# A change to a kernel

A Trainium2 kernel in raw Bass. Each change is traced through the code before it is run; then its result is given, and at the end why.

## The inputs

From the reference program:

~~~python
kernel_name = 'mk_prb_d1_jaxref_r4_e2324d'
_drawn_inputs = setup_inputs
def setup_inputs(seed: int=0):
    np.random.seed(seed)
    _w = jnp.asarray
    def _L0_attn_setup():
        import jax, jax.numpy as jnp
        import numpy as np
        import math
        N_HEADS = 16
        DIM = 256
        B, S = (2, 512)
        def _split_heads(x, n_heads):
            b, s, d = x.shape
            dh = d // n_heads
            return x.reshape(b, s, n_heads, dh).transpose(0, 2, 1, 3)
        key = jax.random.key(seed)
        ks = jax.random.split(key, 9)
        std = 0.02
        inp = {'query': jax.random.normal(ks[0], (B, S, DIM), dtype=jnp.float32), 'mask': jnp.ones((B, S), dtype=jnp.int64), 'q_w': jax.random.normal(ks[1], (DIM, DIM), dtype=jnp.float32) * std, 'q_b': jnp.zeros((DIM,), dtype=jnp.float32), 'k_w': jax.random.normal(ks[2], (DIM, DIM), dtype=jnp.float32) * std, 'k_b': jnp.zeros((DIM,), dtype=jnp.float32), 'v_w': jax.random.normal(ks[3], (DIM, DIM), dtype=jnp.float32) * std, 'v_b': jnp.zeros((DIM,), dtype=jnp.float32), 'out_w': jax.random.normal(ks[4], (DIM, DIM), dtype=jnp.float32) * std, 'out_b': jnp.zeros((DIM,), dtype=jnp.float32)}
        return inp
    _L0_attn_in = _L0_attn_setup()
    def _L0_ffn_setup():
        import jax, jax.numpy as jnp
        import numpy as np
        FP8_MAX = 448.0
        def quant_fp8(x):
            amax = jnp.max(jnp.abs(x)).astype(jnp.float32)
            scale = jnp.minimum(FP8_MAX / jnp.maximum(amax, 1e-12), FP8_MAX)
            x_fp8 = jnp.clip(x * scale, -FP8_MAX, FP8_MAX).astype(jnp.float8_e4m3fn)
            return (x_fp8, 1.0 / scale)
        key = jax.random.key(seed)
        k1, k2, k3 = jax.random.split(key, 3)
        B, S, IN, OUT = (4, 2048, 256, 256)
        input = jax.random.normal(k1, (B, S, IN), dtype=jnp.float32)
        bound = 1.0 / np.sqrt(IN)
        weight = jax.random.uniform(k2, (OUT, IN), dtype=jnp.float32, minval=-bound, maxval=bound)
        bias = jax.random.uniform(k3, (OUT,), dtype=jnp.float32, minval=-bound, maxval=bound)
        return {'input': input, 'weight': weight, 'bias': bias}
    _L0_ffn_in = _L0_ffn_setup()
    _d = {'L0_attn_query': _L0_attn_in['query'], 'L0_attn_mask': _L0_attn_in['mask'], 'L0_attn_q_w': _L0_attn_in['q_w'], 'L0_attn_q_b': _L0_attn_in['q_b'], 'L0_attn_k_w': _L0_attn_in['k_w'], 'L0_attn_k_b': _L0_attn_in['k_b'], 'L0_attn_v_w': _L0_attn_in['v_w'], 'L0_attn_v_b': _L0_attn_in['v_b'], 'L0_attn_out_w': _L0_attn_in['out_w'], 'L0_attn_out_b': _L0_attn_in['out_b'], 'L0_ffn_weight': _L0_ffn_in['weight'], 'L0_ffn_bias': _L0_ffn_in['bias']}
    _x0 = _d['L0_attn_query']
    _d['L0_attn_query'] = jax.random.normal(jax.random.fold_in(jax.random.key(seed), 1), (1, 4096, 256), dtype=_x0.dtype)
    del _x0
    return _d
def setup_inputs(seed=0):
    import zlib
    import numpy as np
    out = dict(_drawn_inputs(seed))
    spreads = {'L0_attn_q_b': (0.0, 0.8),
     'L0_attn_k_b': (0.0, 0.8),
     'L0_attn_v_b': (0.0, 0.316),
     'L0_attn_out_b': (0.0, 0.1)}
    factors = {'L0_attn_q_w': 8.0, 'L0_attn_k_w': 8.0, 'L0_attn_v_w': 8.0}
    for name, (base, spread) in spreads.items():
        noise = np.random.default_rng([zlib.crc32(name.encode()), seed]).standard_normal(out[name].shape)
        drawn = base * np.exp(spread * noise) if base else spread * noise
        out[name] = jnp.asarray(drawn.astype(out[name].dtype))
    for name, factor in factors.items():
        out[name] = (out[name] * factor).astype(out[name].dtype)
    return out
~~~

## The kernel

This version passes the check below. Parts that the changes do not touch are left out, as marked.

~~~python
from contextlib import ExitStack
import concourse.bass as bass
from concourse import mybir
ALU = mybir.AluOpType
ACT = mybir.ActivationFunctionType
AX = mybir.AxisListType
F32 = mybir.dt.float32
BF16 = mybir.dt.bfloat16
I32 = mybir.dt.int32
P = 128
HEADS = 16
EPS = 1e-5
FP8_MAX = 448.0
FP8_MIN_NORMAL = 2.0 ** -6
ROUND_TO_3_BITS = 1.5 * 2.0 ** 20
EXPONENT_BITS = 0x7F800000
PARTS = 3
TERMS = 6
OVERFLOW_MARGIN = 2.0 ** 10
HEADROOM = 16.0
LEAD = 3
EARLY = 2
WIDE = 2
BUFS = 3
RING = 12
VCOLS = 32
def program(nc, x, wq, bq, wk, bk, wv, bv, wo, bo, wf, bf, out):
    _, S, D = x.shape
    DH = D // HEADS
    KD = D // P
    NT = S // P
    CHUNK = 512
    CT = CHUNK // P
    NCH = S // CHUNK
    QB = 4
    UQ = QB * CHUNK
    UNITS = S // UQ
    KT = S // P
    STEPS = UNITS * KT
    UT = UQ // P
    KROWS = TERMS * DH
    STACK = KROWS + PARTS
    UT4 = QB * KT
    UE = -(-UT4 // WIDE)
    HT, HE = UNITS * UT4, UNITS * UE
    AK = 64
    SCALE = float(DH) ** -0.5
    NH1 = HEADS + 1
    assert (KD, UNITS, DH, TERMS * DH, RING % WIDE) == (2, 2, 16, 96, 0)
    q_dram = nc.dram_tensor("q_parts", [PARTS, NH1 * DH, S], BF16, kind="Internal").ap()
    k_dram = nc.dram_tensor("k_parts", [PARTS, NH1 * DH, S], BF16, kind="Internal").ap()
    xnT_dram = nc.dram_tensor("xnT_copy", [P, KD, S], F32, kind="Internal").ap()
    with ExitStack() as ctx:
        def sb(name, shape, dt=F32):
            return ctx.enter_context(nc.sbuf_tensor(name, shape, dt))
        def sem(name):
            return ctx.enter_context(nc.semaphore(name))
        x_all = sb("x_all", [P, NT, D])
        xn_all = sb("xn_all", [P, NT, D])
# ... lines 60 to 73 left out
        amax = sb("amax", [P, 2, 8])
        amax_all = sb("amax_all", [P, 2])
# ... lines 76 to 82 left out
        xnc = [probs[:, i * CT * D:(i + 1) * CT * D].rearrange("p (t d) -> p t d", t=CT) for i in range(2)]
        xnTc = [probs[:, (2 + i) * CT * D:(3 + i) * CT * D].rearrange("p (k c) -> p k c", k=KD) for i in range(2)]
        xnT_again = [probs[:, i * CT * D:(i + 1) * CT * D].rearrange("p (k c) -> p k c", k=KD) for i in range(4)]
        mcol = sb("mcol", [P, UT])
        mpart = sb("mpart", [P, S // CHUNK])
# ... lines 88 to 101 left out
        w8T = sb("w8T", [P, KD, D], BF16)
        cx = xnc[0]
        ctxT = xnTc[0]
        y_sb = [parts[i][:, 0, :] for i in range(2)]
        res = rest
        o_out = [qt[0], qt[1]]
        banks = ctx.enter_context(nc.psum_tensor("banks", [P, 8, CHUNK], F32))
        acc = banks[:, 6, :]
        misc = banks[:, 7, :]
        x_in = [sem("x_in_first"), sem("x_in_rest")]
        w_in = {n: sem(f"w_in_{n}") for n in "qkvof"}
        bias_in = sem("bias_in")
        consts = sem("consts")
        ln_chain = sem("ln_chain")
        var_ready = sem("var_ready")
        root_ready = sem("root_ready")
        xn_ready = sem("xn_ready")
        amax_ready = sem("amax_ready")
        amax_shared = sem("amax_shared")
        xnc_ready = sem("xnc_ready")
        turned = sem("turned")
        xT_ready = sem("xT_ready")
        xT_saved = [sem(f"xT_saved{i}") for i in range(2)]
        xT_back = [sem(f"xT_back{i}") for i in range(4)]
        qk_done = sem("qk_done")
        hi_done = sem("hi_done")
        rest_done = sem("rest_done")
        mid_done = sem("mid_done")
        lo_done = sem("lo_done")
        parts_saved = [sem(f"parts_saved{i}") for i in range(4)]
        v_mm = sem("v_mm")
        v_done = sem("v_done")
        flag_ok = sem("flag_ok")
# ... lines 135 to 169 left out
        REST_0, LO_0, SAVED_0, V_0 = 4, 4, 16, 4
        SAVES = 32 * 4 + 16 * 4
# ... lines 172 to 175 left out
        FIRST_MAX = {4: (0,), 5: (1,), 6: (2, 3)}
        def term(o, par):
            return 2 + 2 * par + o, parts[2 * par + o]
        def saved_before(cc, second_half):
            if second_half:
                return cc * 16 + (SAVED_0 + 32 * 4)
            return cc * 32 + SAVED_0
        def exp_of(tile):
            u, r = divmod(tile, UT4)
            return u * UE + r // WIDE, r % WIDE, min(WIDE, UT4 - r // WIDE * WIDE)
        def banks_user(e):
            return BUFS if e >= BUFS else e + HE - ((HE - 1 - e) // BUFS * BUFS + e)
        def ring_user(tile):
            u, r = divmod(tile, UT4)
            r -= RING
            if r < 0:
                u, r = u - 1, r + RING
                r += (UT4 - 1 - r) // RING * RING
            return u * KT + r // QB
# ... lines 195 to 199 left out
        def _(sp):
            wn = {"q": wq, "k": wk, "v": wv, "o": wo, "f": wf}
            def load_w(n):
                sp.dma_start(w_sb[n][:, :, :], wn[n].rearrange("(k p) n -> p k n", p=P)).then_inc(w_in[n], 16)
            def load_x(t0, t1, s):
                sp.dma_start(x_all[:, t0:t1, :], x_v[:, t0:t1, :]).then_inc(s, 16)
# ... lines 206 to 211 left out
            for i, b in enumerate((bq, bk)):
                sp.dma_start(qk_bias[:, i, :], b.rearrange("(k p) -> p k", p=P),
                             allow_slow_non_contiguous=True).then_inc(bias_in, 16)
            for i in range(2):
                sp.dma_start(bv_sb[:, i, :], bv.partition_broadcast(P)).then_inc(bias_in, 16)
# ... lines 217 to 220 left out
            for t, b in ((bo_sb, bo), (bf_sb, bf)):
                for i in range(2):
                    sp.dma_start(t[:, i, :], b.partition_broadcast(P)).then_inc(bias_in, 16)
            for s, n in ((rest_done, REST_0), (lo_done, LO_0), (v_done, V_0),
                         (y_done, 2), (res_done, 2), (out_ready, 2),
                         (out_saved[0], OUT_0), (out_saved[1], OUT_0), (c_turned, 1),
                         (xT_saved[0], SAVED_0), (xT_saved[1], SAVED_0)):
                sp.sem_inc(s, n)
            for i in range(4):
                sp.sem_inc(parts_saved[i], SAVED_0)
            for c in (first, second):
                sp.sem_inc(c.exp_done, EXP_0)
                sp.sem_inc(c.pv_done, PV_0)
                sp.sem_inc(c.acc_free, ACC_0)
            def save_parts(n, cc, par, half):
                cols = bass.ds(n * CHUNK, CHUNK)
                for o in range(2):
                    dram = (q_dram, k_dram)[o]
                    if o or half:
                        sp.wait_ge(lo_done, n * 2 + (LO_0 + o + 1 + half * 2 * NCH))
                    buf = parts[2 * par + o]
                    sp.dma_start(dram[:, half * P:(half + 1) * P, cols].rearrange("a r c -> r a c"),
                                 buf[:, :, :]).then_inc(parts_saved[2 * par + o], 16)
                    if half == 0:
                        sp.dma_start(dram[:, HEADS * DH:NH1 * DH, cols].rearrange("a r c -> r a c"),
                                     buf[0:DH, :, :]).then_inc(parts_saved[2 * par + o], 16)
            with sp.Fori(0, NCH // 2) as cc:
                for par in range(2):
                    n = cc * 2 + par
                    sp.wait_ge(lo_done, n * 2 + (LO_0 + 1))
                    sp.dma_start(xnT_dram[:, :, bass.ds(n * CHUNK, CHUNK)], xnTc[par][:, :, :]
                                 ).then_inc(xT_saved[par], 16)
                    save_parts(n, cc, par, 0)
            def load_xT(n):
                sp.dma_start(xnT_again[n % 4][:, :, :], xnT_dram[:, :, n * CHUNK:(n + 1) * CHUNK]
                             ).then_inc(xT_back[n % 4], 16)
            for n in range(4):
                sp.wait_ge(xT_saved[n % 2], SAVED_0 + 16 * (NCH // 2))
                if n < 2:
                    sp.wait_ge(turned, 2 * (NCH - 1 + n))
                else:
                    sp.wait_ge(v_mm, 2 * (NCH - 1 + n - 2))
                load_xT(n)
            for i in range(4):
                sp.wait_ge(parts_saved[i], SAVED_0 + 32 * 4)
            def load_q(c, head, u):
                rows, cols = bass.ds(head * DH, DH), slice(u * UQ, (u + 1) * UQ)
                at = 0
                for a in (3, 2, 1):
                    for i in range(a):
                        sp.dma_start(q_st[at:at + DH, cols], q_dram[i, rows, cols]).then_inc(c.q_in[u], 16)
                        at += DH
            def load_k(c, head, half):
                rows, cols = bass.ds(head * DH, DH), slice(half * (S // 2), (half + 1) * (S // 2))
                for at, i in enumerate((0, 0, 0, 1, 1, 2)):
                    sp.dma_start(k_st[at * DH:(at + 1) * DH, cols], k_dram[i, rows, cols]).then_inc(c.k_in[half], 16)
            def load_rows(c, u, count):
                sp.wait_ge(c.row_ready, count)
                for i in range(PARTS):
                    sp.dma_start(q_st[KROWS + i:KROWS + i + 1, u * UQ:(u + 1) * UQ]
                                 .rearrange("o (t c) -> o t c", c=P),
                                 neg_row[i * UT:(i + 1) * UT, :]).then_inc(c.row_in[u], 16)
            def load_first_head(c):
                for u in range(2):
                    load_k(c, 0, u)
                    load_q(c, 0, u)
            load_first_head(first)
            for n in range(NCH):
                if n + 4 < NCH:
                    sp.wait_ge(qk_done, 2 * (NCH + n + 1))
                    load_xT(n + 4)
                if n == NCH - 1:
                    load_rows(first, 0, 1)
                save_parts(n, n // 2, n % 2, 1)
            for i in range(4):
                sp.wait_ge(parts_saved[i], SAVED_0 + SAVES)
            def attend(c):
                if c.full:
                    load_first_head(c)
                    load_rows(c, 0, 1)
                with sp.Fori(0, HEADS) as h:
                    nxt = sp.snap(h + 1)
                    if not c.full:
                        sp.wait_ge(xq_used, h + 1)
                        half_cols = xnT_dram.rearrange("p k s -> p (k s)")
                        sp.dma_start(xq, half_cols[:, bass.ds(h * CHUNK, CHUNK)]).then_inc(xq_in, 16)
                    load_rows(c, 1, h * 2 + 2)
                    sp.wait_ge(c.st_done, h * HE + UE)
                    load_q(c, nxt, 0)
                    sp.wait_ge(c.st_done, h * HE + (exp_of(UT4 + UT4 // 2 - 1)[0] + 1))
                    load_k(c, nxt, 0)
                    if not c.full:
                        load_rows(c, 0, h * 2 + 3)
                    sp.wait_ge(c.st_done, h * HE + HE)
                    load_k(c, nxt, 1)
                    load_q(c, nxt, 1)
                    if c.full:
                        load_rows(c, 0, h * 2 + 3)
                for u in range(2):
                    sp.wait_ge(c.q_in[u], 16 * TERMS * NH1)
                    sp.wait_ge(c.k_in[u], 16 * TERMS * NH1)
# ... lines 322 to 324 left out
            with sp.If(ok < P):
                attend(second)
                sp.wait_ge(pass2_end, 3)
            with sp.Fori(0, NT // 4) as g:
                for b in range(2):
                    sp.wait_ge(out_ready, g * 2 + (b + 1 + 2))
                    sp.dma_start(out_v[:, bass.ds(g * 4 + 2 * b, 2), :],
                                 o_out[b][:, :].rearrange("p (t d) -> p t d", t=2)).then_inc(out_saved[b], 16)
            for b in range(2):
                sp.wait_ge(out_saved[b], OUT_0 + 16 * (NT // 4))
        @block.gpsimd
        def _(pool):
            count = [0]
            def constant(ins):
                count[0] += 1
                ins.then_inc(consts, 1)
                pool.wait_ge(consts, count[0])
            constant(pool.memset(ident[:, :], 0.0))
# ... lines 343 to 347 left out
            constant(pool.memset(k_st[KROWS:STACK, :], 1.0))
            constant(pool.memset(ones[:, :], 1.0))
            constant(pool.memset(zeros[:, :], 0.0))
            constant(pool.memset(neg[:, :, :], 0.0))
            def stage_chunk(n, par):
                pool.tensor_copy(xnc[par][:, :, :], xn_all[:, bass.ds(n * CT, CT), :]).then_inc(xnc_ready, 1)
            def low(n, par):
                for o in range(2):
                    pool.wait_ge(mid_done, n * 2 + (o + 1))
                    buf = term(o, par)[1]
                    pool.tensor_tensor(buf[:, 2, :], rest[o][:, :], buf[:, 1, :], ALU.subtract).then_inc(lo_done, 1)
            pool.wait_ge(xn_ready, 1)
            for par in range(2):
                stage_chunk(par, par)
            with pool.Fori(0, NCH // 2 - 1) as cc:
                for par in range(2):
                    n = cc * 2 + par
                    pool.wait_ge(turned, n * 2 + 2)
                    pool.wait_ge(xn_ready, cc + 2)
                    stage_chunk(n + 2, par)
                    low(n, par)
            for par in range(2):
                low(NCH - 2 + par, par)
            RMAX = bass.bass_isa.ReduceOp.max
            pool.wait_ge(amax_ready, 1)
            pool.partition_all_reduce(amax_all[:, :], amax[:, :, 7], P, RMAX).then_inc(amax_shared, 1)
            with pool.Fori(0, NCH // 2) as cc:
                for par in range(2):
                    low(cc * 2 + (NCH + par), par)
            pool.wait_ge(v_done, V_0 + 2 * NCH)
            def attend(c):
                with pool.Fori(0, HEADS) as h:
                    for half in range(2):
                        pool.wait_ge(c.pv_done, h * STEPS + (PV_0 - STEPS) + KT + (half + 1) * (KT // 2))
                        rows = slice(half * (KT // 2), (half + 1) * (KT // 2))
                        pool.tensor_copy(v_st[:, rows, 0:DH], v_all[:, rows, bass.ds(h * DH, DH)]
                                         ).then_inc(c.v_in[half], 1)
            attend(first)
            pool.wait_ge(flag_ready, 1)
            ok = pool.value_load(flag[0:1, 0:1], min_val=0, max_val=P)
            with pool.If(ok < P):
                attend(second)
                pool.wait_ge(pass2_end, 3)
            with pool.Fori(0, NT // 4) as g:
                pool.wait_ge(c_turned, g + 1)
                pool.tensor_copy(cx[:, :, :], ctx_all[:, bass.ds(g * 4, 4), :]).then_inc(cx_ready, 1)
        @block.scalar
        def _(act):
            def root(g):
                act.wait_ge(var_ready, g + 1)
                act.activation(ln[:, 1, :], ln[:, 0, :], ACT.Sqrt).then_inc(root_ready, 1)
            def copy_turned(n, par, save_count):
                for k in range(KD):
                    act.wait_ge(turned, n * 2 + (k + 1))
                    if k == 0:
                        act.wait_ge(xT_saved[par], save_count)
                    act.activation(xnTc[par][:, k, :], banks[:, k, :], ACT.Copy).then_inc(xT_ready, 1)
            def high(n, cc, par, o, half):
                bank, buf = term(o, par)
                act.wait_ge(parts_saved[2 * par + o], saved_before(cc, half))
                act.wait_ge(qk_done, n * 2 + (o + 1))
                act.activation(buf[:, 0, :], banks[:, bank, :], ACT.Identity,
                               bias=qk_bias[:, o, half:half + 1]).then_inc(hi_done, 1)
            def middle(n, par, o):
                act.wait_ge(rest_done, n * 2 + (REST_0 + o + 1))
                act.activation(term(o, par)[1][:, 1, :], rest[o][:, :], ACT.Copy).then_inc(mid_done, 1)
# ... lines 414 to 416 left out
            def group(cc, last):
                if not last:
                    root(cc + 1)
                for par in range(2):
                    n = cc * 2 + par
                    high(n, cc, par, 0, 0)
                    high(n, cc, par, 1, 0)
                    if not (last and par):
                        copy_turned(n + 1, 1 - par, cc * 16 + (SAVED_0 + 16 * par))
                    middle(n, par, 0)
                    middle(n, par, 1)
# ... lines 428 to 437 left out
            def attend(c):
                def exps(h, e):
                    tile = e // UE * UT4 + e % UE * WIDE
                    wide = exp_of(tile)[2]
                    at = tile % UT4 % RING * CHUNK
                    act.wait_ge(c.st_done, h * HE + (e + 1))
                    used = max(ring_user(i) for i in range(tile, tile + wide))
                    act.wait_ge(c.pv_done, h * STEPS + (PV_0 + used + 1))
                    bank = WIDE * (e % BUFS)
                    act.activation(probs[:, at:at + wide * CHUNK].rearrange("p (t c) -> p t c", t=wide),
                                   banks[:, bank:bank + wide, :], ACT.Exp, scale=SCALE).then_inc(c.exp_done, 1)
                act.wait_ge(consts, 9)
                act.activation(table_pad[:, :], ones[:, :], ACT.Exp)
                with act.Fori(0, HEADS) as h:
                    for e in range(HE):
                        exps(h, e)
                for e in range(LEAD + EARLY):
                    exps(HEADS, e)
            attend(first)
            act.wait_ge(flag_ready, 1)
            ok = act.value_load(flag[0:1, 0:1], min_val=0, max_val=P)
            with act.If(ok < P):
                attend(second)
                act.wait_ge(second.exp_done, EXP_0 + HEADS * HE + LEAD + EARLY)
                act.sem_inc(pass2_end, 1)
                act.wait_ge(pass2_end, 3)
            with act.Fori(0, NT // 4) as g:
                for b in range(2):
                    act.wait_ge(c_turned, g + 2)
                    act.activation(ctxT[:, b, :], banks[:, b, :], ACT.Copy).then_inc(cT_ready, 1)
        @block.vector
        def _(dve):
            links = [0]
            def link(ins):
                links[0] += 1
                ins.then_inc(ln_chain, 1)
                dve.wait_ge(ln_chain, links[0])
            def make_scale(i):
                g, r, s, inv = (fscale[:, i, j:j + 1] for j in range(4))
                link(dve.tensor_scalar(g, amax_all[:, i:i + 1], 1e-12, None, ALU.max))
                link(dve.reciprocal(r, g))
                link(dve.tensor_scalar(s, r, FP8_MAX, FP8_MAX, ALU.mult, ALU.min))
                link(dve.reciprocal(inv, s))
            def quantise(dst, src, s, step):
                y, c, r = (t[:, :] for t in qt)
                step(dve.tensor_scalar(y, src, s, None, ALU.mult))
                step(dve.tensor_scalar(c.bitcast(I32), y.bitcast(I32), EXPONENT_BITS, None, ALU.bitwise_and))
                step(dve.tensor_scalar(c, c, FP8_MIN_NORMAL, ROUND_TO_3_BITS, ALU.max, ALU.mult))
                step(dve.tensor_tensor(r, y, c, ALU.add))
                step(dve.tensor_tensor(y, r, c, ALU.subtract))
                return dve.tensor_scalar(dst, y, FP8_MAX, -FP8_MAX, ALU.min, ALU.max)
            LN_LINKS = 9
            def normalise_rows(g):
                done = [0]
                def step(ins):
                    done[0] += 1
                    ins.then_inc(ln_chain, 1)
                    dve.wait_ge(ln_chain, g * LN_LINKS + done[0])
                for i in range(8):
                    last = dve.bn_stats(stats[:, i, :], x_all[:, bass.ds(g * 8 + i, 1), :].rearrange("p o d -> p (o d)"))
                step(last)
                even, odd = stats[:, :, 0:3], stats[:, :, 3:6]
                dve.tensor_tensor(ln[:, 1, :], even[:, :, 1], odd[:, :, 1], ALU.add)
                dve.tensor_tensor(ln[:, 2, :], even[:, :, 1], odd[:, :, 1], ALU.subtract)
                step(dve.tensor_tensor(ln[:, 3, :], even[:, :, 2], odd[:, :, 2], ALU.add))
                dve.tensor_scalar(ln[:, 5, :], ln[:, 1, :], 0.5, None, ALU.mult)
                dve.tensor_tensor(ln[:, 4, :], ln[:, 2, :], ln[:, 2, :], ALU.mult)
                step(dve.tensor_scalar(ln[:, 3, :], ln[:, 3, :], 1.0 / D, EPS, ALU.mult, ALU.add))
                dve.scalar_tensor_tensor(out=ln[:, 0, :], in0=ln[:, 4, :], scalar=0.25, in1=ln[:, 3, :],
                                         op0=ALU.mult, op1=ALU.add).then_inc(var_ready, 1)
                dve.wait_ge(root_ready, g + 1)
                step(dve.reciprocal(ln[:, 2, :], ln[:, 1, :]))
                step(dve.tensor_tensor(ln[:, 3, :], ln[:, 2, :], ln[:, 2, :], ALU.mult))
                step(dve.tensor_tensor(ln[:, 3, :], ln[:, 3, :], ln[:, 0, :], ALU.mult))
                step(dve.tensor_scalar(ln[:, 3, :], ln[:, 3, :], -0.5, 1.5, ALU.mult, ALU.add))
                step(dve.tensor_tensor(ln[:, 4, :], ln[:, 2, :], ln[:, 3, :], ALU.mult))
                for i in range(8):
                    tile = bass.ds(g * 8 + i, 1)
                    last = dve.tensor_scalar(xn_all[:, tile, :], x_all[:, tile, :], ln[:, 5, i:i + 1],
                                             ln[:, 4, i:i + 1], ALU.subtract, ALU.mult)
                last.then_inc(xn_ready, 1)
                dve.wait_ge(xn_ready, g + 1)
                step(dve.tensor_reduce(amax[:, 0, bass.ds(g, 1)], xn_all[:, bass.ds(g * 8, 8), :], AX.XY, ALU.max,
                                       apply_absolute_value=True))
                assert done[0] == LN_LINKS
            def remainders(n, par, half, outputs=(0, 1)):
                for o in outputs:
                    bank, buf = term(o, par)
                    dve.wait_ge(lo_done, n * 2 + (LO_0 - 2 + o + 1))
                    dve.wait_ge(hi_done, n * 2 + (o + 1))
                    dve.scalar_tensor_tensor(out=rest[o][:, :], in0=banks[:, bank, :],
                                             scalar=qk_bias[:, o, half:half + 1], in1=buf[:, 0, :],
                                             op0=ALU.add, op1=ALU.subtract).then_inc(rest_done, 1)
            def values(n):
                for b in range(2):
                    dve.wait_ge(v_mm, n * 2 + (b + 1))
                    dve.tensor_tensor(v_all[:, bass.ds(n * CT + 2 * b, 2), :],
                                      banks[:, 6 + b, :].rearrange("p (t d) -> p t d", t=2), bv_sb[:, :, :],
                                      ALU.add).then_inc(v_done, 1)
            dve.wait_ge(x_in[0], 16 * 4)
            normalise_rows(0)
            dve.wait_ge(x_in[1], 16 * 3)
            with dve.Fori(0, NCH // 2 - 1) as cc:
                normalise_rows(cc + 1)
                for par in range(2):
                    remainders(cc * 2 + par, par, 0)
                    values(cc * 2 + par)
            for par in range(2):
                remainders(NCH - 2 + par, par, 0)
                values(NCH - 2 + par)
            links[0] = LN_LINKS * 4
            dve.wait_ge(w_in["f"], 16)
            wf_flat = w_sb["f"][:, :, :].rearrange("p k n -> p (k n)")
            dve.tensor_reduce(amax[:, 0, 7:8], amax[:, 0, 0:4], AX.X, ALU.max)
            dve.tensor_reduce(amax[:, 1, 7:8], wf_flat, AX.X, ALU.max, apply_absolute_value=True
                              ).then_inc(amax_ready, 1)
            def quantise_weight():
                dve.wait_ge(lo_done, LO_0 + 4 * NCH)
                quantise(w8T[:, :, :].rearrange("p k n -> p (k n)"), wf_flat, fscale[:, 1, 2:3], link
                         ).then_inc(xq_used, 1)
                dve.wait_ge(xq_used, 1)
            QUANT_STEPS = 6
            qn = [0]
            def attend(c):
                MAX_LINKS = 4 + c.full * UT
                SUM_LINKS = 1 if c.full else 2
                HEAD_LINKS = 2 * (MAX_LINKS + SUM_LINKS)
                def chain(ins, count):
                    ins.then_inc(c.chain, 1)
                    dve.wait_ge(c.chain, count)
                def maxima(job0, link0):
                    if c.full:
                        with dve.Fori(0, UT) as i:
                            for kb in range(S // CHUNK):
                                dve.wait_ge(c.misc_full, i * (S // CHUNK) + (job0 + kb + 1))
                                dve.tensor_reduce(mpart[:, kb:kb + 1], misc, AX.X, ALU.max).then_inc(c.misc_free, 1)
                            dve.wait_ge(c.misc_free, i * (S // CHUNK) + (job0 + S // CHUNK))
                            chain(dve.tensor_reduce(mcol[:, bass.ds(i, 1)], mpart[:, :], AX.X, ALU.max),
                                  i + (link0 + 1))
                        link0 = link0 + UT
                    else:
                        for j in range(c.max_jobs):
                            some_maxima(j, job0)
                        dve.wait_ge(c.misc_free, job0 + c.max_jobs)
                    minus_maxima(job0 + c.max_jobs, link0)
                def some_maxima(j, job0):
                    dve.wait_ge(c.misc_full, job0 + (j + 1))
                    dve.tensor_reduce(mcol[:, 4 * j:4 * j + 4], misc[:, 0:4 * AK].rearrange("p (t k) -> p t k", t=4),
                                      AX.X, ALU.max).then_inc(c.misc_free, 1)
                def minus_maxima(job, link0):
                    negate(link0)
                    to_rows(job)
                def negate(link0):
                    above = 0.0 if c.full else HEADROOM / SCALE
                    chain(dve.tensor_scalar(neg_full[:, :], mcol[:, :], -1.0, -above, ALU.mult, ALU.add), link0 + 1)
                    chain(dve.tensor_copy(neg[:, 0, :], neg_full[:, :]), link0 + 2)
                    chain(dve.tensor_tensor(neg_rest[:, :], neg_full[:, :], neg[:, 0, :], ALU.subtract), link0 + 3)
                    chain(dve.tensor_copy(neg[:, 1, :], neg_rest[:, :]), link0 + 4)
                    dve.tensor_tensor(neg[:, 2, :], neg_rest[:, :], neg[:, 1, :], ALU.subtract).then_inc(c.neg_ready, 1)
                def to_rows(job):
                    dve.wait_ge(c.misc_full, job + 1)
                    dve.tensor_copy(neg_row[:, :], misc.bitcast(BF16)[0:PARTS * UT, 0:P]
                                    ).then_inc(c.row_ready, 1)
                    dve.wait_ge(c.row_ready, neg_count[0])
                    dve.sem_inc(c.misc_free, 1)
                neg_count = [1]
                def take_sums(h, u, link0):
                    dve.wait_ge(c.pv_done, h * STEPS + (PV_0 + (u + 1) * KT))
                    dve.tensor_copy(o_sb[:, :], acc).then_inc(c.acc_free, 1)
                    dve.wait_ge(c.acc_free, h * 2 + (u + 1 + ACC_0))
                    if not c.full:
                        chain(dve.scalar_tensor_tensor(out=o_junk[:, :], in0=o_sb[:, :], scalar=OVERFLOW_MARGIN,
                                                       in1=zeros[:, :].to_broadcast([P, CHUNK]), op0=ALU.mult,
                                                       op1=ALU.mult, accum_out=o_inf[:, bass.ds(h * 2 + u, 1)]),
                              link0 + 1)
                def normalise(h, u, job, link0):
                    sums = misc.rearrange("p (c j d) -> p c j d", c=4, j=QB)
                    dve.wait_ge(c.misc_full, job + 1)
                    chain(dve.reciprocal(rden[:, :].rearrange("p (c j) -> p c j", c=4), sums[:, :, :, DH]), link0 + 1)
                    for cc in range(4):
                        dst = ctx_all[:, u * UT:(u + 1) * UT, bass.ds(h * DH, DH)]
                        last = dve.tensor_tensor(
                            dst.rearrange("p (j c) d -> p c j d", c=4)[:, cc], sums[:, cc, :, 0:DH],
                            rden[:, QB * cc:QB * (cc + 1)].unsqueeze(2).to_broadcast([P, QB, DH]), ALU.mult)
                    last.then_inc(c.misc_free, 1)
                if not c.full:
                    for n in range(NCH - 1):
                        remainders(NCH + n, n % 2, 1)
                        for j in FIRST_MAX.get(n, ()):
                            some_maxima(j, 0)
                    dve.wait_ge(c.misc_free, c.max_jobs)
                    negate(0)
                    remainders(2 * NCH - 1, 1, 1, (0,))
                    to_rows(c.max_jobs)
                    remainders(2 * NCH - 1, 1, 1, (1,))
                    dve.wait_ge(amax_shared, 1)
                    make_scale(0)
                    make_scale(1)
                    link(dve.tensor_tensor(out_scale[:, :], fscale[:, 0, 3:4], fscale[:, 1, 3:4], ALU.mult))
                    quantise_weight()
                else:
                    maxima(0, 0)
                JOB0 = c.max_jobs + 1
                with dve.Fori(0, HEADS) as h:
                    job = h * c.head_jobs + JOB0
                    lk = h * HEAD_LINKS + MAX_LINKS
                    neg_count[0] = h * 2 + 2
                    maxima(job, lk)
                    take_sums(h, 0, lk + MAX_LINKS)
                    normalise(h, 0, job + (c.max_jobs + 1), lk + (MAX_LINKS + SUM_LINKS - 1))
                    if not c.full:
                        dve.wait_ge(xq_in, h * 16 + 16)
                        qn[0] = 0
                        def qstep(ins):
                            qn[0] += 1
                            ins.then_inc(quant_chain, 1)
                            dve.wait_ge(quant_chain, h * QUANT_STEPS + qn[0])
                        quantise(x8T[:, :, :].rearrange("p k s -> p (k s)")[:, bass.ds(h * CHUNK, CHUNK)], xq,
                                 fscale[:, 0, 2:3], qstep).then_inc(xq_used, 1)
                        two = x_all[:, bass.ds(h * 2, 2), :]
                        qstep(dve.tensor_tensor(two, two, bo_sb[:, :, :], ALU.add))
                    neg_count[0] = h * 2 + 3
# ... lines 660 to 663 left out
            attend(first)
            link(dve.tensor_reduce(all_ok[:, 0:1], o_inf[:, :], AX.X, ALU.add))
            dve.tensor_scalar(all_ok[:, 1:2], all_ok[:, 0:1], 0.0, None, ALU.is_equal).then_inc(flag_ok, 1)
            dve.wait_ge(flag_sum, 1)
            dve.tensor_copy(flag[0:1, 0:1], misc[0:1, 0:1]).then_inc(flag_ready, 1)
            dve.wait_ge(flag_ready, 1)
            ok = dve.value_load(flag[0:1, 0:1], min_val=0, max_val=P)
            with dve.If(ok < P):
                attend(second)
                dve.wait_ge(second.misc_free, HEADS * second.head_jobs + second.max_jobs + 1)
                dve.sem_inc(pass2_end, 1)
                dve.wait_ge(pass2_end, 3)
            with dve.Fori(0, NT // 4) as g:
                for b in range(2):
                    dve.wait_ge(out_ready, g * 2 + (b + 1))
                    dve.wait_ge(ffn_done, g * 2 + (b + 1))
                    dve.scalar_tensor_tensor(out=y_sb[b], in0=banks[:, 4 + b, :], scalar=out_scale[:, 0:1],
                                             in1=bf_sb[:, :, :].rearrange("p t d -> p (t d)"), op0=ALU.mult,
                                             op1=ALU.add).then_inc(y_done, 1)
                for b in range(2):
                    dve.wait_ge(proj_done, g * 2 + (b + 1))
                    dve.tensor_tensor(res[b][:, :].rearrange("p (t d) -> p t d", t=2),
                                      banks[:, 2 + b, :].rearrange("p (t d) -> p t d", t=2),
                                      x_all[:, bass.ds(g * 4 + 2 * b, 2), :], ALU.add).then_inc(res_done, 1)
                    dve.wait_ge(res_done, g * 2 + (b + 1 + 2))
                    dve.wait_ge(y_done, g * 2 + (2 + 2))
                    dve.wait_ge(out_saved[b], g * 16 + OUT_0)
                    dve.tensor_tensor(o_out[b][:, :], res[b][:, :], y_sb[b], ALU.add).then_inc(out_ready, 1)
        @block.tensor
        def _(pe):
            pe.wait_ge(consts, 9)
            for n in "qkv":
                pe.wait_ge(w_in[n], 16)
            def turn(n, par):
                pe.wait_ge(xnc_ready, n + 1)
                for k in range(KD):
                    for j in range(CT):
                        last = pe.transpose(banks[:, k, j * P:(j + 1) * P], xnc[par][:, j, k * P:(k + 1) * P],
                                            ident[:, :])
                    last.then_inc(turned, 1)
            def project(n, par, half, xT, outputs=(0, 1)):
                for o in outputs:
                    pe.wait_ge(rest_done, n * 2 + (REST_0 - 4 + o + 1))
                    for k in range(KD):
                        last = pe.matmul(banks[:, term(o, par)[0], :],
                                         w_sb["qk"[o]][:, k, half * P:(half + 1) * P],
                                         xT[:, k, :], start=(k == 0), stop=(k == KD - 1))
                    last.then_inc(qk_done, 1)
            def project_v(n, par):
                for b in range(2):
                    pe.wait_ge(v_done, n * 2 + (V_0 - 2 + b + 1))
                    for j in range(2):
                        for k in range(KD):
                            t = 2 * b + j
                            last = pe.matmul(banks[:, 6 + b, j * D:(j + 1) * D],
                                             xnTc[par][:, k, t * P:(t + 1) * P], w_sb["v"][:, k, :],
                                             start=(k == 0), stop=(k == KD - 1))
                    last.then_inc(v_mm, 1)
            def group(cc, last):
                for par in range(2):
                    n = cc * 2 + par
                    pe.wait_ge(xT_ready, n * 2 + 2)
                    project(n, par, 0, xnTc[par])
                    if not (last and par):
                        turn(n + 1, 1 - par)
                    project_v(n, par)
            turn(0, 0)
            with pe.Fori(0, NCH // 2 - 1) as cc:
                group(cc, False)
            group(NCH // 2 - 1, True)
            def attend(c):
                def misc_job(job, ready):
                    if ready:
                        pe.wait_ge(c.misc_free, job)
                def max_job(u, j, job, ready=True):
                    misc_job(job, ready)
                    for i in range(4):
                        at = u * UQ + (4 * j + i) * P
                        last = pe.matmul(misc[:, i * AK:(i + 1) * AK], q_st[0:KROWS, at:at + P], k_st[0:KROWS, 0:AK],
                                         start=True, stop=True)
                    last.then_inc(c.misc_full, 1)
                def all_max_jobs(u, job0, loads):
                    with pe.Fori(0, UT) as i:
                        for s in (c.q_in[u], *c.k_in):
                            pe.wait_ge(s, loads)
                        for kb in range(S // CHUNK):
                            pe.wait_ge(c.misc_free, i * (S // CHUNK) + (job0 + kb))
                            pe.matmul(misc, q_st[0:KROWS, bass.ds(i * P + u * UQ, P)],
                                      k_st[0:KROWS, kb * CHUNK:(kb + 1) * CHUNK], start=True, stop=True
                                      ).then_inc(c.misc_full, 1)
                def turn_maxima(job, count):
                    misc_job(job, True)
                    pe.wait_ge(c.neg_ready, count)
                    pe.transpose(misc.bitcast(BF16)[:, 0:P], neg[:, :, :].rearrange("p a t -> p (a t)"),
                                 ident_bf[:, :]).then_inc(c.misc_full, 1)
                def turn_sums(h, u, job):
                    misc_job(job, True)
                    pe.wait_ge(c.acc_free, h * 2 + (u + 1 + ACC_0))
                    for i in range(4):
                        last = pe.transpose(misc[:, i * P:(i + 1) * P], o_sb[:, i * P:(i + 1) * P], ident[:, :])
                    last.then_inc(c.misc_full, 1)
# ... lines 765 to 827 left out
                    def at(t):
                        return exp_of(QB * t)[0]
# ... lines 830 to 836 left out
                    def maximum_first(u, nxt):
                        j0 = job if u else job + (c.max_jobs + 2)
                        all_max_jobs(u, j0, h * (16 * TERMS) + 16 * TERMS * (1 + nxt))
                        turn_maxima(j0 + c.max_jobs, h * 2 + (2 if u else 3))
# ... lines 841 to 857 left out
            pe.wait_ge(flag_ok, 1)
            pe.matmul(misc[0:1, 0:1], all_ok[:, 1:2], ones[:, :], start=True, stop=True).then_inc(flag_sum, 1)
            pe.wait_ge(flag_ready, 1)
            ok = pe.value_load(flag[0:1, 0:1], min_val=0, max_val=P)
            with pe.If(ok < P):
# ... lines 863 to 865 left out
                pe.wait_ge(pass2_end, 3)
            pe.wait_ge(w_in["o"], 16)
            with pe.Fori(0, NT // 4) as g:
                pe.wait_ge(cx_ready, g + 1)
# ... lines 870 to 892 left out
_INS = ["L0_attn_query", "L0_attn_q_w", "L0_attn_q_b", "L0_attn_k_w", "L0_attn_k_b", "L0_attn_v_w", "L0_attn_v_b",
        "L0_attn_out_w", "L0_attn_out_b", "L0_ffn_weight", "L0_ffn_bias"]
def kernel(**inputs):
# ... lines 896 to 901 left out
    for name in _INS:
# ... lines 903 to 907 left out
        args.append(nc.dram_tensor(f"in_{name}_dram", a.shape, _mybir.dt.from_np(a.dtype), kind="ExternalInput").ap())
    shape = inputs["L0_attn_query"].shape
    args.append(nc.dram_tensor("out_0_dram", shape, _mybir.dt.float32, kind="ExternalOutput").ap())
# ... lines 911 to 914 left out
~~~

## The check

Each version is built for the chip and then run in the instruction-level simulator with its race detector on. The run must end, and the outputs must be finite and agree with the reference within bounds. A version can fail by a data race, a semaphore race, a deadlock, NaN or inf, wrong values, a read of memory that it has not written, or a refusal by the build. The simulator fills memory that was never written with NaN and refuses most reads of bytes that still belong to an earlier tile.

## Change 1, to the kernel above

~~~diff
--- before.py
+++ after.py
@@ -115,6 +115,7 @@
         ln_chain = sem("ln_chain")
         var_ready = sem("var_ready")
         root_ready = sem("root_ready")
+        xn_first = sem("xn_first")
         xn_ready = sem("xn_ready")
         amax_ready = sem("amax_ready")
         amax_shared = sem("amax_shared")
@@ -244,22 +245,26 @@
                     if half == 0:
                         sp.dma_start(dram[:, HEADS * DH:NH1 * DH, cols].rearrange("a r c -> r a c"),
                                      buf[0:DH, :, :]).then_inc(parts_saved[2 * par + o], 16)
-            with sp.Fori(0, NCH // 2) as cc:
+            def save_chunk(cc, par):
+                n = cc * 2 + par
+                sp.wait_ge(lo_done, n * 2 + (LO_0 + 1))
+                sp.dma_start(xnT_dram[:, :, bass.ds(n * CHUNK, CHUNK)], xnTc[par][:, :, :]
+                             ).then_inc(xT_saved[par], 16)
+                save_parts(n, cc, par, 0)
+            with sp.Fori(0, NCH // 2 - 1) as cc:
                 for par in range(2):
-                    n = cc * 2 + par
-                    sp.wait_ge(lo_done, n * 2 + (LO_0 + 1))
-                    sp.dma_start(xnT_dram[:, :, bass.ds(n * CHUNK, CHUNK)], xnTc[par][:, :, :]
-                                 ).then_inc(xT_saved[par], 16)
-                    save_parts(n, cc, par, 0)
+                    save_chunk(cc, par)
             def load_xT(n):
                 sp.dma_start(xnT_again[n % 4][:, :, :], xnT_dram[:, :, n * CHUNK:(n + 1) * CHUNK]
                              ).then_inc(xT_back[n % 4], 16)
-            for n in range(4):
+            for n in range(2):
+                save_chunk(NCH // 2 - 1, n)
+                sp.wait_ge(turned, 2 * (NCH - 1 + n))
+                sp.wait_ge(xT_saved[n], SAVED_0 + 16)
+                load_xT(n)
+            for n in range(2, 4):
+                sp.wait_ge(v_mm, 2 * (NCH - 1 + n - 2))
                 sp.wait_ge(xT_saved[n % 2], SAVED_0 + 16 * (NCH // 2))
-                if n < 2:
-                    sp.wait_ge(turned, 2 * (NCH - 1 + n))
-                else:
-                    sp.wait_ge(v_mm, 2 * (NCH - 1 + n - 2))
                 load_xT(n)
             for i in range(4):
                 sp.wait_ge(parts_saved[i], SAVED_0 + 32 * 4)
@@ -357,8 +362,7 @@
                     buf = term(o, par)[1]
                     pool.tensor_tensor(buf[:, 2, :], rest[o][:, :], buf[:, 1, :], ALU.subtract).then_inc(lo_done, 1)
             pool.wait_ge(xn_ready, 1)
-            for par in range(2):
-                stage_chunk(par, par)
+            stage_chunk(1, 1)
             with pool.Fori(0, NCH // 2 - 1) as cc:
                 for par in range(2):
                     n = cc * 2 + par
@@ -369,11 +373,11 @@
             for par in range(2):
                 low(NCH - 2 + par, par)
             RMAX = bass.bass_isa.ReduceOp.max
-            pool.wait_ge(amax_ready, 1)
-            pool.partition_all_reduce(amax_all[:, :], amax[:, :, 7], P, RMAX).then_inc(amax_shared, 1)
             with pool.Fori(0, NCH // 2) as cc:
                 for par in range(2):
                     low(cc * 2 + (NCH + par), par)
+            pool.wait_ge(amax_ready, 1)
+            pool.partition_all_reduce(amax_all[:, :], amax[:, :, 7], P, RMAX).then_inc(amax_shared, 1)
             pool.wait_ge(v_done, V_0 + 2 * NCH)
             def attend(c):
                 with pool.Fori(0, HEADS) as h:
@@ -486,16 +490,20 @@
                 step(dve.tensor_tensor(r, y, c, ALU.add))
                 step(dve.tensor_tensor(y, r, c, ALU.subtract))
                 return dve.tensor_scalar(dst, y, FP8_MAX, -FP8_MAX, ALU.min, ALU.max)
-            LN_LINKS = 9
-            def normalise_rows(g):
-                done = [0]
-                def step(ins):
-                    done[0] += 1
-                    ins.then_inc(ln_chain, 1)
-                    dve.wait_ge(ln_chain, g * LN_LINKS + done[0])
+            LN_LINKS = 8
+            done = [0]
+            def ln_step(g, ins):
+                done[0] += 1
+                ins.then_inc(ln_chain, 1)
+                dve.wait_ge(ln_chain, g * LN_LINKS + done[0])
+            def row_stats(g):
+                done[0] = 0
                 for i in range(8):
                     last = dve.bn_stats(stats[:, i, :], x_all[:, bass.ds(g * 8 + i, 1), :].rearrange("p o d -> p (o d)"))
-                step(last)
+                ln_step(g, last)
+            def normalise_rows(g):
+                def step(ins):
+                    ln_step(g, ins)
                 even, odd = stats[:, :, 0:3], stats[:, :, 3:6]
                 dve.tensor_tensor(ln[:, 1, :], even[:, :, 1], odd[:, :, 1], ALU.add)
                 dve.tensor_tensor(ln[:, 2, :], even[:, :, 1], odd[:, :, 1], ALU.subtract)
@@ -515,10 +523,9 @@
                     tile = bass.ds(g * 8 + i, 1)
                     last = dve.tensor_scalar(xn_all[:, tile, :], x_all[:, tile, :], ln[:, 5, i:i + 1],
                                              ln[:, 4, i:i + 1], ALU.subtract, ALU.mult)
+                    if i == CT - 1 and isinstance(g, int) and g == 0:
+                        last.then_inc(xn_first, 1)
                 last.then_inc(xn_ready, 1)
-                dve.wait_ge(xn_ready, g + 1)
-                step(dve.tensor_reduce(amax[:, 0, bass.ds(g, 1)], xn_all[:, bass.ds(g * 8, 8), :], AX.XY, ALU.max,
-                                       apply_absolute_value=True))
                 assert done[0] == LN_LINKS
             def remainders(n, par, half, outputs=(0, 1)):
                 for o in outputs:
@@ -535,22 +542,29 @@
                                       banks[:, 6 + b, :].rearrange("p (t d) -> p t d", t=2), bv_sb[:, :, :],
                                       ALU.add).then_inc(v_done, 1)
             dve.wait_ge(x_in[0], 16 * 4)
+            row_stats(0)
             normalise_rows(0)
             dve.wait_ge(x_in[1], 16 * 3)
             with dve.Fori(0, NCH // 2 - 1) as cc:
+                row_stats(cc + 1)
+                remainders(cc * 2, 0, 0)
                 normalise_rows(cc + 1)
-                for par in range(2):
-                    remainders(cc * 2 + par, par, 0)
-                    values(cc * 2 + par)
+                values(cc * 2)
+                remainders(cc * 2 + 1, 1, 0)
+                values(cc * 2 + 1)
             for par in range(2):
                 remainders(NCH - 2 + par, par, 0)
                 values(NCH - 2 + par)
             links[0] = LN_LINKS * 4
-            dve.wait_ge(w_in["f"], 16)
             wf_flat = w_sb["f"][:, :, :].rearrange("p k n -> p (k n)")
-            dve.tensor_reduce(amax[:, 0, 7:8], amax[:, 0, 0:4], AX.X, ALU.max)
-            dve.tensor_reduce(amax[:, 1, 7:8], wf_flat, AX.X, ALU.max, apply_absolute_value=True
-                              ).then_inc(amax_ready, 1)
+            def largest_of_x(g):
+                link(dve.tensor_reduce(amax[:, 0, g:g + 1], xn_all[:, g * 8:(g + 1) * 8, :], AX.XY, ALU.max,
+                                       apply_absolute_value=True))
+            def largest():
+                dve.wait_ge(w_in["f"], 16)
+                dve.tensor_reduce(amax[:, 0, 7:8], amax[:, 0, 0:4], AX.X, ALU.max)
+                dve.tensor_reduce(amax[:, 1, 7:8], wf_flat, AX.X, ALU.max, apply_absolute_value=True
+                                  ).then_inc(amax_ready, 1)
             def quantise_weight():
                 dve.wait_ge(lo_done, LO_0 + 4 * NCH)
                 quantise(w8T[:, :, :].rearrange("p k n -> p (k n)"), wf_flat, fscale[:, 1, 2:3], link
@@ -625,11 +639,14 @@
                         remainders(NCH + n, n % 2, 1)
                         for j in FIRST_MAX.get(n, ()):
                             some_maxima(j, 0)
+                        if n < 4:
+                            largest_of_x(n)
                     dve.wait_ge(c.misc_free, c.max_jobs)
                     negate(0)
                     remainders(2 * NCH - 1, 1, 1, (0,))
                     to_rows(c.max_jobs)
                     remainders(2 * NCH - 1, 1, 1, (1,))
+                    largest()
                     dve.wait_ge(amax_shared, 1)
                     make_scale(0)
                     make_scale(1)
@@ -695,10 +712,12 @@
             for n in "qkv":
                 pe.wait_ge(w_in[n], 16)
             def turn(n, par):
-                pe.wait_ge(xnc_ready, n + 1)
+                pe.wait_ge(xnc_ready, n)
+                turn_tiles(xnc[par])
+            def turn_tiles(src):
                 for k in range(KD):
                     for j in range(CT):
-                        last = pe.transpose(banks[:, k, j * P:(j + 1) * P], xnc[par][:, j, k * P:(k + 1) * P],
+                        last = pe.transpose(banks[:, k, j * P:(j + 1) * P], src[:, j, k * P:(k + 1) * P],
                                             ident[:, :])
                     last.then_inc(turned, 1)
             def project(n, par, half, xT, outputs=(0, 1)):
@@ -727,7 +746,8 @@
                     if not (last and par):
                         turn(n + 1, 1 - par)
                     project_v(n, par)
-            turn(0, 0)
+            pe.wait_ge(xn_first, 1)
+            turn_tiles(xn_all)
             with pe.Fori(0, NCH // 2 - 1) as cc:
                 group(cc, False)
             group(NCH // 2 - 1, True)
~~~

### Trace

1. The diff in order.
 - Semaphores: adds `xn_first`.
 - SP: the Fori over saves shrinks to `NCH // 2 - 1` trips. Chunks 6 and 7 are saved outside it, interleaved with `load_xT(0)` and `load_xT(1)`, and the wait for those two loads drops to `SAVED_0 + 16`.
 - Pool staging: chunk 0 is no longer copied to `xnc[0]`.
 - Pool tail: `partition_all_reduce` moves after the second-half `low` loop.
 - DVE: `LN_LINKS` goes 9 to 8. `row_stats` is split from `normalise_rows`, the per-group maximum and its `xn_ready` wait go, and tile 3 of group 0 increments `xn_first`.
 - DVE loop: becomes `row_stats(cc + 1)`, `remainders(cc * 2, 0, 0)`, `normalise_rows(cc + 1)`, then the rest.
 - DVE `attend`: `largest_of_x(n)` and `largest()` are added.
 - PE: `turn` waits for `n` instead of `n + 1`. Chunk 0 is transposed straight from `xn_all`.
 - The scalar engine has no hunk.

2. Numbers: S=4096, D=256, so NT=32, NCH=8, CT=4, KD=2. A group of 8 tiles is two chunks; there are four groups.

3. SP saves. Chunk 6 is saved with `lo_done` ≥ 12+5=17. Then `turned` ≥ 14 means chunk 6 has left `xnc[0]`, which is the destination `xnT_again[0]`. Chunk 7 gives `turned` ≥ 16 for `xnc[1]`. Does `xT_saved[0]` ≥ 32 really mean that chunk 0 is in DRAM, with four saves on that semaphore? Before chunk 2 is copied, `copy_turned(n + 1, 1 - par, cc * 16 + (SAVED_0 + 16 * par))` at cc=0, par=1 waits for 32, so the save of chunk 0 ends before chunk 2 is saved. The Trainium skill's DMA page warns that two DMAs in flight on one semaphore can fill each other's count; here that wait keeps one in flight per parity. For n=2 and 3, `v_mm` ≥ 14 and 16 plus `xT_saved` ≥ 80 cover the `xnTc` buffers. This closes.

4. Pool staging and PE. Chunk 1 makes `xnc_ready` 1, chunk 2 makes it 2, chunk 7 makes it 7; `turn(n)` waiting for n agrees for n=1 to 7. The first loop trip waits for `turned` ≥ 2 and `xn_ready` ≥ 2 and writes chunk 2 to `xnc[0]`, which has no earlier user now. Chunk 3 into `xnc[1]` waits for `turned` ≥ 4, so chunk 1 has been transposed.

5. `turn_tiles(xn_all)` reads tiles 0 to 3 in columns k*128 onwards, float32 with the same `ident`. `xn_first` is incremented by tile i=3 of `normalise_rows(0)`. The Python test `isinstance(g, int) and g == 0` holds only for the call outside the Fori. Tiles 0 to 2 precede it on the vector queue, which the PSUM page of the Trainium skill calls strict FIFO; the existing `last.then_inc(xn_ready, 1)` has the same form. The operands are legal.

6. Link count. `row_stats` makes 1. `normalise_rows` makes the sum of `ln[:, 3, :]` (2), its scaling (3), the reciprocal (4), three operations on `ln[:, 3, :]` (5, 6, 7) and the final product (8). That equals `LN_LINKS = 8`, so the assert holds and `links[0] = LN_LINKS * 4` = 32 follows on. The old ninth link was the removed reduce.

7. The DVE loop, first trip cc=0. Before it, `normalise_rows(0)` brings `var_ready` to 1 through `.then_inc(var_ready, 1)`. In the trip, `row_stats(1)` waits only for its own link, 9. Then `remainders(0, 0, 0)` with o=0 waits for `lo_done` ≥ 0+4-2+1=3, met by the initial 4, and for `dve.wait_ge(hi_done, n * 2 + (o + 1))`, that is `hi_done` ≥ 1. Who raises it?

8. `hi_done` is raised by `high`, on the scalar engine: `bias=qk_bias[:, o, half:half + 1]).then_inc(hi_done, 1)`. The printed list of `sp.sem_inc` starting values names neither `hi_done` nor `var_ready`. In `group(cc, last)` the first statement is `if not last: root(cc + 1)`, and only afterwards does the loop reach `high(n, cc, par, 0, 0)`. At cc=0 that is `root(1)`, whose first line is `act.wait_ge(var_ready, g + 1)`, so `var_ready` ≥ 2.

9. Who brings `var_ready` to 2? Only the `scalar_tensor_tensor` in `normalise_rows(1)`. In the changed loop that call comes after `remainders(cc * 2, 0, 0)`. In the old loop `normalise_rows(cc + 1)` came first, so `root(1)` was fed before the DVE waited for `hi_done`.

10. Could an unprinted line break the ring? Lines 414 to 416 and 428 to 437 of the scalar engine are left out, among them the calls of `group`. The bodies of `root`, `high` and `group` are printed whole, and no hunk touches this engine. An extra `high` for chunk 0 ahead of `group(0, False)` would push `hi_done` past the counts that `n * 2 + (o + 1)` assumes. The order inside the printed `group` therefore decides.

11. The ring: DVE waits for `hi_done` ≥ 1; the scalar engine has to pass `root(1)` first; that needs `var_ready` ≥ 2; the DVE issues its producer only after its present wait. Each stream takes its waits in program order, so no schedule escapes. PE finishes chunk 0's projections and sets `qk_done`, but `high` is not reached. Pool stops at `xn_ready` ≥ 2, and SP stops at `lo_done` ≥ 5.

12. Remaining places. The removed `xn_ready` wait guarded reads of `ln[:, 4]` and `ln[:, 5]`. Next-group writes to them follow the wait on the last `bn_stats`, which is later on the same FIFO queue. `largest_of_x` for n=0 to 3 continues `links` at 33 to 36. `largest()` issues `amax_ready` after the DVE's last second-half `remainders`, and Pool's `low` loop needs nothing from it, so moving `partition_all_reduce` makes no ring. Whether `xn_all` shares bytes with another buffer lies in lines left out.

13. Weighing: the SP, Pool, PE and link counts agree. The one fault met first, on every schedule, is the wait ring between `remainders(0, 0, 0)` on the DVE and `root(1)` on the scalar engine in the first trip. The forecast is a deadlock before any output is written.

Verdict before the run: it deadlocks (chance of passing: 3 in 100).

### Result

The version deadlocked.

~~~text
DeadlockException: Deadlock detected!
simulate(): machine quiescent with 7 timeline(s) still parked — deadlock:
  Core 0: DVE waits for ACT, ACT waits for DVE.
  The program has branches, so an instruction said to be still to come may never run.
  Core 0: DVE is stuck at I-2655 (TensorScalarPtr, kernel.py:535): hi_done (Sem126) is 0 and must be >= 1. ACT I-758 (Activation, kernel.py:413) would add 1, but comes 3 instructions after I-745, where ACT is stuck; 11 more instructions would add to it.
  Core 0: ACT is stuck at I-745 (Activation, kernel.py:402): var_ready (Sem110) is 1 and must be >= 2. DVE I-2671 (TensorScalarPtr, kernel.py:514) would add 1, but comes 10 instructions after I-2655, where DVE is stuck.
  Core 0: PE is stuck at I-3610 (RegisterAlu, just before kernel.py:727): xT_ready (Sem118) is 2 and must be >= 4. ACT I-776 (Activation, kernel.py:408) would add 1, but comes 8 instructions after I-745, where ACT is stuck; 5 more instructions would add to it.
  Core 0: SP is stuck at I-6252 (FusedRegOps, just before kernel.py:251): lo_done (Sem129) is 4 and must be >= 5. PL I-561 (TensorTensor, kernel.py:363) would add 1, but comes 4 instructions after I-6280, where PL is stuck; 11 more instructions would add to it.
  Core 0: PL is stuck at I-6280 (FusedRegOps, just before kernel.py:358): xn_ready (Sem113) is 1 and must be >= 2. DVE I-2710 (TensorScalarPtr, kernel.py:524) would add 1, but comes 33 instructions after I-2655, where DVE is stuck.
~~~

## Trying a fix

Step 11 found this ring: DVE I-2655 needs `hi_done` 1 from ACT I-758, ACT stands at I-745 in `root(1)` for `var_ready` 2, and DVE I-2671 in `normalise_rows(1)` follows I-2655. `root` must follow chunk 0's `high` calls; moving it keeps the new DVE order.

~~~diff
--- before.py
+++ after.py
@@ -420,10 +420,10 @@
             act.wait_ge(bias_in, 16 * 8)
             def group(cc, last):
-                if not last:
-                    root(cc + 1)
                 for par in range(2):
                     n = cc * 2 + par
                     high(n, cc, par, 0, 0)
                     high(n, cc, par, 1, 0)
+                    if not (last or par):
+                        root(cc + 1)
                     if not (last and par):
                         copy_turned(n + 1, 1 - par, cc * 16 + (SAVED_0 + 16 * par))
~~~

Both `high` calls of the even chunk now run before `root(cc + 1)`, matching `remainders` before `normalise_rows` on the DVE. They need only `qk_done` and `parts_saved`, so `hi_done` can rise; `var_ready` then feeds `root`, and chunk 1 can be copied. Counts stay equal. The main remaining risk is the delayed reading of `xn_all` in `largest_of_x` if unprinted lines alias its bytes, or a race that the deadlock hid. Chance of passing: 86 in 100.

The patched version passed the check.

The run confirms that running both even-chunk `high` calls before `root(cc + 1)` breaks the ring, and neither feared race nor aliasing showed; it was not run on a chip. The patch cures the fault and keeps the change's DVE order. It gives up `root` ahead of those calls: the square root now also waits for `qk_done` and `parts_saved`. The hunks for saving, staging and the maxima were run only together, so the pass does not test any of them alone.

## Why change 1 failed

The rule comes from the code: each engine's stream takes its waits in program order, so two streams that each wait for a later instruction of the other never move. In the kernel before the change, `normalise_rows(cc + 1)` stood first in the DVE loop and fed `root` before the DVE waited for `high`. A chip would hang too: the skill's hang page names an unsatisfiable set of semaphore waits as a cause (not run).

The trace in hindsight. The forecast was right, and steps 7 to 11 decided it. The side waits of step 11 also match for SP and Pool. Its PE remark holds, and the message adds where PE then stops: at `xT_ready` ≥ 4, behind the ring.

Step 10 rested partly on left-out scalar lines; the message settles it, since ACT is stuck in `root` with the activation that raises `hi_done` still to come. Step 12 left open whether `xn_all` shares bytes with another buffer. The patched version keeps the later reads of `xn_all` and passes, so the simulator raised no objection there.

To carry over. When work is reordered inside one engine's stream, list each semaphore that the moved block raises. Check that no wait now ahead of the block depends, directly or through further engines, on a wait for a count that only the block can bring. In a loop, start with the first trip.
